# A change to a kernel

A Trainium2 kernel in raw Bass. Each change is traced through the code before it is run; then its result is given, and at the end why.

## The inputs

From the reference program:

~~~python
kernel_name = 'mk_adaln_d2_jaxref_r8_2a34aa'
~~~

The reference program's inputs, by name, type and shape:

~~~text
L0_attn_x: float32 [4, 512, 128]
L0_attn_W_qkv: float32 [128, 384]
L0_attn_W_out: float32 [128, 128]
L0_ffn_w_router: float32 [128, 8]
L0_ffn_w1: float32 [8, 128, 512]
L0_ffn_b1: float32 [8, 512]
L0_ffn_w2: float32 [8, 512, 128]
L0_ffn_b2: float32 [8, 128]
L0_c: float32 [4, 128]
L0_wmod: float32 [128, 768]
L1_attn_Wqkv: float32 [128, 384]
L1_attn_Wproj: float32 [128, 128]
L1_attn_lambda_q1: float32 [64]
L1_attn_lambda_k1: float32 [64]
L1_attn_lambda_q2: float32 [64]
L1_attn_lambda_k2: float32 [64]
L1_ffn_gate_w: float32 [8, 128]
L1_ffn_w1: float32 [8, 448, 128]
L1_ffn_w2: float32 [8, 128, 448]
L1_ffn_w3: float32 [8, 448, 128]
L1_c: float32 [4, 128]
L1_wmod: float32 [128, 768]
~~~

## The kernel

This version passes the check below. Parts that the changes do not touch are left out, as marked.

~~~python
import math
from contextlib import ExitStack
import numpy as np
import concourse.bass as bass
from concourse import mybir
F32 = mybir.dt.float32
BF16 = mybir.dt.bfloat16
I32 = mybir.dt.int32
ALU = mybir.AluOpType
ACT = mybir.ActivationFunctionType
AX = mybir.AxisListType
P = 128
B, T, D = 4, 512, 128
# ... lines 14 to 16 left out
E = 8
# ... lines 18 to 20 left out
class Chain:
    def __init__(self, eng, sem, base=0):
        self.eng, self.sem, self.base, self.n = eng, sem, base, 0
# ... lines 24 to 26 left out
    def wait(self):
        self.eng.wait_ge(self.sem, self.base + self.n)
# ... lines 29 to 47 left out
    return tok.astype(np.float32), np.stack(feat, axis=1).astype(np.float32)
def phase_setup_and_attention0(nc, dram, sb, ps, sem):
    x_sb, mod = sb["x"], sb["mod"]
    PS = ps
    with ExitStack() as ctx:
        def buf(name, shape, dt=F32):
            return ctx.enter_context(nc.sbuf_tensor(name, shape, dt))
        def semaphore(name):
# ... lines 56 to 106 left out
        def _(sp):
# ... lines 108 to 112 left out
            sp.dma_start(sb["ident"][:], dram["ident"]).then_inc(const_in, 16)
# ... lines 114 to 123 left out
        def _(gp):
# ... lines 125 to 127 left out
            gp.wait_ge(pool, 1)
            for b in range(B):
                gp.wait_ge(var_ready, b + 1)
                nc.gpsimd.tensor_tensor(rstd[:, b * NI:(b + 1) * NI], veps[:, b * NI:(b + 1) * NI],
                                        sb["minus_half"][:, 0:NI], ALU.pow).then_inc(rstd_ready, 1)
            for b in range(B):
                gp.wait_ge(q_prod, 2 * b + 2)
                nc.gpsimd.tensor_tensor(qr[:, b, :], qc[:, b, :], qs[:, b, :], ALU.add).then_inc(q_rot, 1)
                gp.wait_ge(k_prod, 2 * b + 2)
                nc.gpsimd.tensor_tensor(kr[:, b], kc[:, b], ks[:, b], ALU.add).then_inc(k_rot, 1)
        @block.vector
        def _(ve):
            ch = Chain(ve, dve)
            def spread_silu(layer):
                ve.wait_ge(silu_done, layer + 1)
                nc.vector.tensor_copy(silu_b[:, layer], silu_c[:, layer, :].unsqueeze(2).to_broadcast([P, B, P])
                                      ).then_inc(silu_spread, 1)
            def finish_mod(layer):
                ve.wait_ge(mod_raw, 2 * B * (layer + 1))
                m = mod[:, layer]
                for part in (SCALE_A, SCALE_B):
                    ch.step(nc.vector.tensor_scalar(m[:, :, part, :], m[:, :, part, :], 1.0, None, ALU.add))
                for n, part in enumerate((GATE_A, GATE_B)):
                    ch.step(nc.vector.scalar_tensor_tensor(gabs[:, layer, :, n], m[:, :, part, :], -1.0,
                                                           m[:, :, part, :], ALU.mult, ALU.max))
                    ch.step(nc.vector.tensor_scalar(gsign[:, layer, :, n], m[:, :, part, :], 0.0, 2.0, ALU.is_ge, ALU.mult))
                ch.wait()
                ch.link(nc.vector.tensor_scalar(gsign[:, layer], gsign[:, layer], 1.0, None, ALU.subtract))
                for n, part in enumerate((GATE_A, GATE_B)):
                    ch.step(nc.vector.scalar_tensor_tensor(m[:, :, part, :], gabs[:, layer, :, n], 0.25,
                                                           gsign[:, layer, :, n], ALU.max, ALU.mult))
                ch.wait()
            spread_silu(0)
            for b in range(B):
# ... lines 162 to 168 left out
                nc.vector.tensor_scalar(veps[:, b * NI:(b + 1) * NI], mv[:, b * NI:(b + 1) * NI, 1], EPS, None,
                                        ALU.add).then_inc(var_ready, 1)
            finish_mod(0)
            for b in range(B):
                ve.wait_ge(rstd_ready, b + 1)
                for t in range(b * NI, (b + 1) * NI):
                    ch.step(nc.vector.tensor_scalar(h[:, t, :], x_sb[:, t, :], mv[:, t, 0:1], rstd[:, t:t + 1],
                                                    ALU.subtract, ALU.mult))
                ch.wait()
                hb = h[:, b * NI:(b + 1) * NI, :]
                ch.link(nc.vector.tensor_tensor(hb, hb, mod[:, 0, b, SCALE_A:SCALE_A + 1, :].to_broadcast([P, NI, D]), ALU.mult))
                nc.vector.tensor_tensor(hb, hb, mod[:, 0, b, SHIFT_A:SHIFT_A + 1, :].to_broadcast([P, NI, D]), ALU.add
                                        ).then_inc(h_ready, 1)
            ve.wait_ge(attn_in, 6 * 16)
            for b in range(B):
                ve.wait_ge(q_mm, b + 1)
                nc.vector.tensor_tensor(qc[:, b, :], PS[:, 0, :], rope_f[:, 0, :], ALU.mult).then_inc(q_prod, 1)
                nc.vector.tensor_tensor(qs[:, b, :], PS[:, 1, :], rope_f[:, 1, :], ALU.mult).then_inc(q_prod, 1)
                ve.wait_ge(k_mm, b + 1)
                for n, dst in enumerate((kc, ks)):
                    nc.vector.tensor_tensor(
                        dst[:, b].rearrange("p i (h d) -> p i h d", d=HD),
                        PS[:, 2:2 + NI, n * D:(n + 1) * D].rearrange("p i (h d) -> p i h d", d=HD),
                        rope_t[:, n].unsqueeze(2).to_broadcast([P, NI, H0, HD]), ALU.mult).then_inc(k_prod, 1)
# ... lines 193 to 200 left out
            for b in range(B):
                ve.wait_ge(k_exp, b + 1)
                nc.vector.scalar_tensor_tensor(k_feat[:, b], kr[:, b], 0.0, ke[:, b], ALU.max, ALU.add).then_inc(kf_ready, 1)
                ve.wait_ge(q_exp, b + 1)
                nc.vector.scalar_tensor_tensor(q_feat[:, b], qr[:, b], 0.0, qe[:, b], ALU.max, ALU.add).then_inc(qf_ready, 1)
            for b in range(B):
                ve.wait_ge(kv_mm, b + 1)
                nc.vector.tensor_tensor(bd[:, b, :], PS[:, 6 + b % 2, 0:D + H0], bdmask[:], ALU.mult).then_inc(bd_ready, 1)
            for b in range(B):
# ... lines 210 to 213 left out
                nc.vector.tensor_tensor(o[:, b].rearrange("p i (h d) -> p i h d", d=HD),
                                        nd[:, :, 0:D].rearrange("p i (h d) -> p i h d", d=HD),
                                        rden[:, b].unsqueeze(3).to_broadcast([P, NI, H0, HD]), ALU.mult).then_inc(o_ready, 1)
            for b in range(B):
                ve.wait_ge(out_mm, b + 1)
                ch.link(nc.vector.tensor_tensor(upd[:, b], PS[:, 6 + b % 2, :].rearrange("p (i d) -> p i d", d=D),
                                                mod[:, 0, b, GATE_A:GATE_A + 1, :].to_broadcast([P, NI, D]), ALU.mult))
                xb = x_sb[:, b * NI:(b + 1) * NI, :]
                nc.vector.tensor_tensor(xb, xb, upd[:, b], ALU.add).then_inc(x_ready, 1)
# ... lines 223 to 225 left out
        def _(ac):
            ac.wait_ge(mod_in, 2 * 16)
            nc.scalar.activation(silu_c[:, 0, :], c_t[:, 0, :], ACT.Silu).then_inc(silu_done, 1)
            nc.scalar.activation(silu_c[:, 1, :], c_t[:, 1, :], ACT.Silu).then_inc(silu_done, 1)
            def evacuate_mod(layer, banks):
                for b in range(B):
                    b0 = banks + 2 * (b % 2)
                    flat = mod[:, layer, b].rearrange("p a d -> p (a d)")
                    ac.wait_ge(mod_mm, B * layer + b + 1)
                    nc.scalar.copy(flat[:, 0:4 * D], PS[:, b0, :]).then_inc(mod_raw, 1)
                    nc.scalar.copy(flat[:, 4 * D:], PS[:, b0 + 1, 0:2 * D]).then_inc(mod_raw, 1)
            evacuate_mod(0, 0)
            for b in range(B):
                ac.wait_ge(ht_mm, b + 1)
                nc.scalar.copy(h_t[:, b, :], PS[:, 6 + b % 2, :]).then_inc(ht_ready, 1)
            ac.wait_ge(ones_ready, 1)
            for b in range(B):
                ac.wait_ge(k_mm, b + 1)
                ac.wait_ge(k_prod, 2 * b + 2)
                nc.scalar.copy(v_one[:, b, :, 0:D], PS[:, 2:2 + NI, 2 * D:3 * D]).then_inc(v_ready, 1)
            for b in range(B):
                ac.wait_ge(k_min, b + 1)
                nc.scalar.activation(ke[:, b], km[:, b], ACT.Exp).then_inc(k_exp, 1)
                ac.wait_ge(q_min, b + 1)
                nc.scalar.activation(qe[:, b], qm[:, b], ACT.Exp).then_inc(q_exp, 1)
            for b in range(B):
                ac.wait_ge(ot_mm, b + 1)
                nc.scalar.copy(o_t[:, b, :], PS[:, 4 + b % 2, :]).then_inc(ot_ready, 1)
            evacuate_mod(1, 0)
        @block.tensor
        def _(pe):
            def mod_products(layer, banks):
                for b in range(B):
                    if b >= 2:
                        pe.wait_ge(mod_raw, 2 * (B * layer + b - 1))
                    b0 = banks + 2 * (b % 2)
                    nc.tensor.matmul(PS[:, b0, :], silu_b[:, layer, b, :], wmod[:, layer, 0:4 * D], start=True, stop=True)
                    nc.tensor.matmul(PS[:, b0 + 1, 0:2 * D], silu_b[:, layer, b, :], wmod[:, layer, 4 * D:],
# ... lines 264 to 268 left out
            for b in range(B):
# ... lines 270 to 272 left out
                for i in range(NI):
                    last = nc.tensor.transpose(PS[:, 6 + b % 2, i * P:(i + 1) * P], h[:, b * NI + i, :], sb["ident"][:])
# ... lines 275 to 309 left out
            for b in range(B):
# ... lines 311 to 313 left out
                for i in range(NI):
                    last = nc.tensor.transpose(PS[:, 4 + b % 2, i * P:(i + 1) * P], o[:, b, i, :], sb["ident"][:])
# ... lines 316 to 331 left out
def phase_experts(nc, dram, sb, ps, layer):
    K = layer + 1
    F = (F0, F1)[layer]
    FC = F // 4
    S = most_tiles(K)
    x_sb, mod, PS, ident = sb["x"], sb["mod"], ps, sb["ident"]
    slots_h, slots_y = dram["slots_h"], dram["slots_y"]
    L = f"{layer}"
    with ExitStack() as ctx:
        def buf(name, shape, dt=F32):
            return ctx.enter_context(nc.sbuf_tensor(name + L, shape, dt))
        def semaphore(name):
            return taken(nc, sb, name + L)
        stats = buf("f_stats", [P, NT, 6])
        mv = buf("f_mv", [P, NT, 2])
        veps = buf("f_veps", [P, NT])
        rstd = buf("f_rstd", [P, NT])
        h = buf("f_h", [P, NT, D])
        h_t = buf("f_ht", [P, NT, P])
        top = buf("f_top", [P, NT])
        shifted = buf("f_shifted", [P, NT, E])
        weight = buf("f_weight", [P, NT, E])
        rest = buf("f_rest", [P, NT, E])
        first = buf("f_first", [P, NT, E])
        best = buf("f_best", [P, K, NT])
        lead = buf("f_lead", [P, NT])
        chosen = buf("f_chosen", [P, K, NT, E])
        member = buf("f_member", [P, NT, E], BF16)
        total = buf("f_total", [P, NT])
        gate = buf("f_gate", [P, K, NT])
        more = buf("f_more", [P, E, 16])
        tiles = buf("f_tiles", [P, E])
        upto = buf("f_upto", [P, E])
        base = buf("f_base", [P, E])
        ones_e = buf("f_ones_e", [P, E])
        place = buf("f_place", [P, NT, E])
        own = buf("f_own", [P, NT, E])
        pos_f = buf("f_pos_f", [P, K, NT])
        pos = buf("f_pos", [P, K, NT], I32)
        past = buf("f_past", [1, S, E])
        eid_f = buf("f_eid_f", [1, S])
        eid = buf("f_eid", [1, S], I32)
# ... lines 374 to 381 stand in the diff
        dve, pool = semaphore("f_dve"), semaphore("f_pool")
        (var_ready, rstd_ready, h_ready, ht_mm, ht_ready, logits_mm, shifted_ready, weight_ready, member_ready,
         ranks_mm, pos_ready, eid_ready, scattered) = (semaphore("f_" + n) for n in (
             "var_ready", "rstd_ready", "h_ready", "ht_mm", "ht_ready", "logits_mm", "shifted_ready", "weight_ready",
             "member_ready", "ranks_mm", "pos_ready", "eid_ready", "scattered"))
        hg_in = [semaphore(f"f_hg_in{q}_") for q in range(2)]
        y_out = [semaphore(f"f_y_out{q}_") for q in range(2)]
        (hgt_mm, hgt_ready, up_mm, hid_ready, hidt_mm, hidt_ready, down_mm, y_ready, sil_ready, x_ready, out_done
         ) = (semaphore("f_" + n) for n in (
             "hgt_mm", "hgt_ready", "up_mm", "hid_ready", "hidt_mm", "hidt_ready", "down_mm", "y_ready", "sil_ready",
# ... lines 392 to 404 stand in the diff
            with sp.Fori(0, S // 2) as k:
# ... lines 406 to 412 stand in the diff
            if layer:
                for b in range(B):
                    sp.wait_ge(x_ready, b + 1)
                    sp.dma_start(dram["out"][b].rearrange("(p i) d -> p i d", i=NI),
                                 x_sb[:, b * NI:(b + 1) * NI, :]).then_inc(out_done, 16)
                sp.wait_ge(out_done, 16 * B)
        @block.gpsimd
        def _(gp):
            for b in range(B):
                gp.wait_ge(var_ready, b + 1)
                nc.gpsimd.tensor_tensor(rstd[:, b * NI:(b + 1) * NI], veps[:, b * NI:(b + 1) * NI],
                                        sb["minus_half"][:, 0:NI], ALU.pow).then_inc(rstd_ready, 1)
            gp.wait_ge(sb["zeroed"], 16)
            gp.wait_ge(pos_ready, 1)
            for k in range(K):
                for t in range(NT):
# ... lines 429 to 434 stand in the diff
                for k in range(K):
                    nc.gpsimd.indirect_dma_start(
                        out=back[:, t, k, :], out_offset=None, in_=slots_y[0:S * P, :],
                        in_offset=bass.IndirectOffsetOnAxis(ap=pos[:, k, t:t + 1], axis=0)).then_inc(back_in[t // NI], 16)
        @block.vector
        def _(ve):
            ch = Chain(ve, dve)
            def wide(ap):
                return ap.unsqueeze(2).to_broadcast([P, NT, E])
            for b in range(B):
                for t in range(b * NI, (b + 1) * NI):
                    ch.step(nc.vector.bn_stats(stats[:, t, :], x_sb[:, t, :]))
                ch.wait()
                for t in range(b * NI, (b + 1) * NI):
                    ch.step(nc.vector.bn_aggr(mv[:, t, :], stats[:, t, :]))
                ch.wait()
                nc.vector.tensor_scalar(veps[:, b * NI:(b + 1) * NI], mv[:, b * NI:(b + 1) * NI, 1], EPS, None,
                                        ALU.add).then_inc(var_ready, 1)
            for b in range(B):
                ve.wait_ge(rstd_ready, b + 1)
                for t in range(b * NI, (b + 1) * NI):
                    ch.step(nc.vector.tensor_scalar(h[:, t, :], x_sb[:, t, :], mv[:, t, 0:1], rstd[:, t:t + 1],
                                                    ALU.subtract, ALU.mult))
                ch.wait()
                hb = h[:, b * NI:(b + 1) * NI, :]
                ch.link(nc.vector.tensor_tensor(hb, hb, mod[:, layer, b, SCALE_B:SCALE_B + 1, :].to_broadcast([P, NI, D]), ALU.mult))
                nc.vector.tensor_tensor(hb, hb, mod[:, layer, b, SHIFT_B:SHIFT_B + 1, :].to_broadcast([P, NI, D]), ALU.add
                                        ).then_inc(h_ready, 1)
            ve.wait_ge(logits_mm, 1)
            logits = PS[:, 2, 0:NT * E].rearrange("p (t e) -> p t e", e=E)
            ch.link(nc.vector.tensor_reduce(top[:], logits, AX.X, ALU.max))
            nc.vector.tensor_tensor(shifted[:], logits, wide(top[:]), ALU.subtract).then_inc(shifted_ready, 1)
# ... lines 467 to 469 left out
            for k in range(K):
                ch.link(nc.vector.tensor_reduce(best[:, k, :], left[:], AX.X, ALU.max))
                ch.link(nc.vector.tensor_tensor(first[:], left[:], wide(best[:, k, :]), ALU.is_ge))
                ch.link(nc.vector.tensor_tensor(first[:], first[:], sb["falling"][:].unsqueeze(1).to_broadcast([P, NT, E]), ALU.mult))
                ch.link(nc.vector.tensor_reduce(lead[:], first[:], AX.X, ALU.max))
                ch.link(nc.vector.tensor_tensor(chosen[:, k], first[:], wide(lead[:]), ALU.is_equal))
                if k + 1 < K:
                    ch.link(nc.vector.scalar_tensor_tensor(rest[:], chosen[:, k], -2.0, left[:], ALU.mult, ALU.add))
                    left = rest
            if K == 1:
                nc.vector.tensor_copy(member[:], chosen[:, 0]).then_inc(member_ready, 1)
                ch.link(nc.vector.tensor_reduce(total[:], weight[:], AX.X, ALU.add))
            else:
                nc.vector.tensor_tensor(member[:], chosen[:, 0], chosen[:, 1], ALU.add).then_inc(member_ready, 1)
                ch.link(nc.vector.tensor_tensor(total[:], best[:, 0, :], best[:, 1, :], ALU.add))
            ch.link(nc.vector.reciprocal(total[:], total[:]))
            for k in range(K):
                ch.step(nc.vector.tensor_tensor(gate[:, k, :], best[:, k, :], total[:], ALU.mult))
            ve.wait_ge(ranks_mm, 1)
            rank = PS[:, 3, 0:NT * E].rearrange("p (t e) -> p t e", e=E)
            count = PS[:, 3, NT * E:(NT + 1) * E]
            table = sb["table"]
            ch.link(nc.vector.tensor_tensor(more[:], count.unsqueeze(2).to_broadcast([P, E, 16]),
                                            table[:, 0:16].unsqueeze(1).to_broadcast([P, E, 16]), ALU.is_gt))
            ch.link(nc.vector.tensor_reduce(tiles[:], more[:], AX.X, ALU.add))
            ch.link(nc.vector.tensor_tensor_scan(upto[:], ones_e[:], tiles[:], 0.0, ALU.mult, ALU.add))
            ch.link(nc.vector.tensor_tensor(base[:], upto[:], tiles[:], ALU.subtract))
            ch.link(nc.vector.tensor_scalar(base[:], base[:], float(P), None, ALU.mult))
            ch.link(nc.vector.tensor_tensor(place[:], rank, base[:].unsqueeze(1).to_broadcast([P, NT, E]), ALU.add))
            for k in range(K):
                ch.link(nc.vector.tensor_tensor(own[:], place[:], chosen[:, k], ALU.mult))
                ch.link(nc.vector.tensor_reduce(pos_f[:, k, :], own[:], AX.X, ALU.add))
            nc.vector.tensor_copy(pos[:], pos_f[:]).then_inc(pos_ready, 1)
            ch.link(nc.vector.tensor_tensor(past[:], table[0:1, 16:16 + S].unsqueeze(2).to_broadcast([1, S, E]),
                                            upto[0:1, :].unsqueeze(1).to_broadcast([1, S, E]), ALU.is_ge))
# ... lines 505 to 545 stand in the diff
                for t in range(b * NI, (b + 1) * NI):
                    if K == 1:
                        ch.step(nc.vector.scalar_tensor_tensor(upd[:, t, :], back[:, t, 0, :], gate[:, 0, t:t + 1], gb,
                                                               ALU.mult, ALU.mult))
                    else:
                        ch.step(nc.vector.tensor_scalar(upd[:, t, :], back[:, t, 0, :], gate[:, 0, t:t + 1], None, ALU.mult))
                if K == 2:
                    ch.wait()
                    for t in range(b * NI, (b + 1) * NI):
                        ch.step(nc.vector.scalar_tensor_tensor(upd[:, t, :], back[:, t, 1, :], gate[:, 1, t:t + 1],
                                                               upd[:, t, :], ALU.mult, ALU.add))
                    ch.wait()
                    ub = upd[:, b * NI:(b + 1) * NI, :]
                    ch.step(nc.vector.tensor_tensor(ub, ub, gb.unsqueeze(1).to_broadcast([P, NI, D]), ALU.mult))
                ch.wait()
                xb = x_sb[:, b * NI:(b + 1) * NI, :]
                nc.vector.tensor_tensor(xb, xb, upd[:, b * NI:(b + 1) * NI, :], ALU.add).then_inc(x_ready, 1)
            ve.wait_ge(x_ready, B)
        @block.scalar
        def _(ac):
            for b in range(B):
                ac.wait_ge(ht_mm, b + 1)
                nc.scalar.copy(h_t[:, b * NI:(b + 1) * NI, :], PS[:, b % 2, :]).then_inc(ht_ready, 1)
            ac.wait_ge(shifted_ready, 1)
# ... lines 570 to 599 stand in the diff
                pe.wait_ge(h_ready, b + 1)
                if b >= 2:
                    pe.wait_ge(ht_ready, b - 1)
                for i in range(NI):
                    last = nc.tensor.transpose(PS[:, b % 2, i * P:(i + 1) * P], h[:, b * NI + i, :], ident[:])
                last.then_inc(ht_mm, 1)
            pe.wait_ge(sb["experts_in"][layer], 16 * sb["experts_loads"][layer])
            for b in range(B):
                pe.wait_ge(ht_ready, b + 1)
                for t in range(b * NI, (b + 1) * NI):
                    last = nc.tensor.matmul(PS[:, 2, t * E:(t + 1) * E], h_t[:, t, :], sb["router"][:, layer, :],
                                            start=True, stop=True)
            last.then_inc(logits_mm, 1)
            pe.wait_ge(member_ready, 1)
            rank = PS[:, 3, 0:(NT + 1) * E].rearrange("p (t e) -> p t e", e=E)
            flat = member[:].rearrange("p t e -> p (t e)")
            nc.tensor.matmul(PS[:, 3, 0:NT * E], sb["below"], flat, start=True, stop=False, skip_group_check=True)
            for t in range(NT):
                last = nc.tensor.matmul(rank[:, t + 1:NT + 1, :], sb["ones"],
                                        member[:, t:t + 1, :].to_broadcast([P, NT - t, E]),
                                        start=False, stop=(t == NT - 1), skip_group_check=True)
# ... lines 621 to 677 stand in the diff
NQ = T // P
CQ, CK = 2 * D // HD, D // 2 // HD
TG = T // KVH
PARTS = 3
ROWS = PARTS * PARTS * HD
LAMBDA_INIT = 0.8 - 0.6 * math.exp(-0.3)
RING = 4
MASKED = -3.0e38
POOL_TOKENS = 32
def query_order():
    return np.arange(P).reshape(2, 2, CQ).transpose(0, 2, 1).reshape(P)
MAX_GRANULES = [(3, [0]), (3, [1]), (3, [2]), (3, [3]), (2, [0]), (2, [1]), (2, [2]), (2, [3]),
                (1, [0, 1]), (1, [2, 3]), (0, [0, 1, 2, 3])]
EXP_TILES = [(0, [0, 1]), (0, [2, 3]), (1, [0, 1]), (1, [2, 3]), (2, [0, 1, 2, 3]), (3, [0, 1, 2, 3])]
NA, NE = len(MAX_GRANULES), len(EXP_TILES)
def phase_attention1(nc, dram, sb, ps):
    x_sb, mod, PS, ident = sb["x"], sb["mod"], ps, sb["ident"]
    with ExitStack() as ctx:
        def buf(name, shape, dt=F32):
            return ctx.enter_context(nc.sbuf_tensor("a_" + name, shape, dt))
        def semaphore(name):
            return taken(nc, sb, "a_" + name)
        wqk = buf("wqk", [P, 3 * D])
        wv = wqk[:, 2 * D + D // 2:]
        wproj = buf("wproj", [P, D])
        ident_b, mask = sb["ident_b"], sb["mask"]
        lams = buf("lams", [1, 4, KVH * HD])
        lprod = buf("lprod", [1, 2, KVH * HD])
        lsum = buf("lsum", [1, 2])
        lexp = buf("lexp", [1, 2])
        one_row = buf("one_row", [1, P])
        coef = buf("coef", [P, 2])
# ... lines 710 to 741 left out
        (at_mm, at_ready, y_mm, y_ready, z_mm, x_ready) = (semaphore(n) for n in (
            "at_mm", "at_ready", "y_mm", "y_ready", "z_mm", "x_ready"))
# ... lines 744 to 755 left out
        with ExitStack() as inner:
            def now(name, shape, dt=F32):
                return inner.enter_context(nc.sbuf_tensor("a_" + name, shape, dt))
# ... lines 759 to 764 left out
            with nc.Block() as block:
# ... lines 766 to 785 left out
                def _(gp):
                    ch = Chain(gp, pool)
                    nc.gpsimd.memset(max_wide[:], 0.0).then_inc(fills, 1)
                    gp.wait_ge(fills, 1)
                    for r in range(RING):
                        nc.gpsimd.memset(k_g[r][64:96, :], 1.0).then_inc(fills, 1)
                    gp.wait_ge(fills, RING + 1)
                    for r in range(2):
                        nc.gpsimd.memset(v_g[r][:], 0.0).then_inc(pool, 1)
                        gp.wait_ge(pool, r + 1)
                        nc.gpsimd.memset(v_g[r][:, :, HD:HD + 1], 1.0).then_inc(fills, 1)
                    ch.n = 2
                    for b in range(B):
                        gp.wait_ge(var_ready, b + 1)
                        nc.gpsimd.tensor_tensor(rstd[:, b * NI:(b + 1) * NI], veps[:, b * NI:(b + 1) * NI],
                                                sb["minus_half"][:, 0:NI], ALU.pow).then_inc(rstd_ready, 1)
                    for b in range(B):
                        q = b % 2
                        gp.wait_ge(split2, 2 * (b + 1))
# ... lines 805 to 808 left out
                def _(ve):
                    ch = Chain(ve, dve)
                    for b in range(B):
# ... lines 812 to 817 left out
                        nc.vector.tensor_scalar(veps[:, b * NI:(b + 1) * NI], mv[:, b * NI:(b + 1) * NI, 1], EPS, None,
                                                ALU.add).then_inc(var_ready, 1)
                    ve.wait_ge(lam_in, 16)
                    ch.link(nc.vector.tensor_tensor(lprod[:], lams[:, 0:2, :], lams[:, 2:4, :], ALU.mult))
                    nc.vector.tensor_reduce(lsum[:], lprod[:], AX.X, ALU.add).then_inc(lam_sum, 1)
                    nc.vector.memset(one_row[:], 1.0).then_inc(lam_sum, 1)
                    def normalise(b):
# ... lines 825 to 828 left out
                        for i in range(NI):
                            t = b * NI + i
                            ch.step(nc.vector.tensor_scalar(h[q][:, i, :], x_sb[:, t, :], mv[:, t, 0:1], rstd[:, t:t + 1],
                                                            ALU.subtract, ALU.mult))
                        ch.wait()
                        ch.link(nc.vector.tensor_tensor(h[q][:], h[q][:], mod[:, 1, b, SCALE_A:SCALE_A + 1, :].to_broadcast([P, NI, D]), ALU.mult))
                        nc.vector.tensor_tensor(h[q][:], h[q][:], mod[:, 1, b, SHIFT_A:SHIFT_A + 1, :].to_broadcast([P, NI, D]),
                                                ALU.add).then_inc(h_ready, 1)
# ... lines 837 to 851 left out
                    for n in range(2):
                        ch.step(nc.vector.tensor_scalar(coef4[:, n, 1:2], coef[:, 0:1], LAMBDA_INIT, -(1.0 - LAMBDA_INIT),
                                                        ALU.add, ALU.mult))
# ... lines 855 to 858 left out
                def _(ac):
                    for b in range(B):
                        q = b % 2
                        ac.wait_ge(ht_mm, b + 1)
                        if b >= 2:
                            ac.wait_ge(v_mm, b - 1)
                        nc.scalar.copy(h_t[q][:].rearrange("f (p i) -> f i p", i=NI),
                                       PS[:, q, :].rearrange("f (i p) -> f i p", i=NI)).then_inc(ht_ready, 1)
                        if b >= 2:
                            ac.wait_ge(parts_out[b - 2], 4 * 16)
                        for n in range(3):
                            rows = P if n < 2 else D // 2
                            if n == 0:
                                ac.wait_ge(q_mm, b + 1)
                            if n == 2:
                                ac.wait_ge(k_mm, b + 1)
                            nc.scalar.copy(part[q][0:rows, 0, n, :], PS[0:rows, 2 + n, :]).then_inc(split1, 1)
                        ac.wait_ge(v_mm, b + 1)
                        nc.scalar.copy(v_sb[q][:], PS[:, 5, 0:NI * D // 2].rearrange("p (i d) -> p i d", i=NI)).then_inc(v_ready, 1)
                        ac.wait_ge(split_r, 3 * (b + 1))
                        for rows, n in areas:
                            nc.scalar.copy(part[q][0:rows, 1, n], rest[q][0:rows, n]).then_inc(split2, 1)
                    ac.wait_ge(lam_sum, 2)
                    nc.scalar.activation(lexp[:], lsum[:], ACT.Exp).then_inc(lam_exp, 1)
                @block.tensor
                def _(pe):
                    def transposed(b):
# ... lines 886 to 889 left out
                        for i in range(NI):
                            last = nc.tensor.transpose(PS[:, q, i * P:(i + 1) * P], h[q][:, i, :], ident[:])
# ... lines 892 to 913 left out
        with ExitStack() as inner:
            prob = [[inner.enter_context(nc.sbuf_tensor(f"a_prob{q}_{kb}", [P, JH, T - kb * P], F32)) for kb in range(NQ)]
                    for q in range(2)]
            with nc.Block() as block:
                def each_group(eng, body):
                    for r in range(RING):
                        body(0, r)
                    with eng.Fori(1, GROUPS // RING - 1) as j:
                        for r in range(RING):
                            body(j, r)
                    for r in range(RING):
                        body(GROUPS // RING - 1, r)
                def past(j, r, n):
                    return not isinstance(j, int) or RING * j + r >= n
                def ahead(j, r, n):
                    return not isinstance(j, int) or RING * j + r + n < GROUPS
# ... lines 930 to 955 left out
                def _(gp):
                    def cut_out(g, keys):
                        b, t0 = g // KVH, g % (2 * KVH) * TG
                        if keys:
                            gp.wait_ge(stage_in[b % 2], 16 * 2 * PARTS * PARTS * (b // 2 + 1))
                            if g >= RING:
                                gp.wait_ge(score_mm, NE * (g - RING + 1))
# ... lines 963 to 967 left out
                        nc.gpsimd.tensor_scalar(dst, src, 1.0, 1.0, ALU.mult, ALU.mult).then_inc(
                            group_ready if keys else group_ready_q, 1)
                    def causal(g, kb):
                        gp.wait_ge(exp_done, NE * g + (2, 4, 5, 6)[kb])
# ... lines 972 to 974 left out
                    gp.wait_ge(fills, RING + 3)
# ... lines 976 to 988 left out
                def _(pe):
# ... lines 990 to 1038 left out
                    def outputs_t(g, mt):
                        pe.wait_ge(o_copied, g)
                        if mt is not None:
# ... lines 1042 to 1044 left out
                        for i in range(NQ):
                            last = nc.tensor.transpose(PS[:, 7, i * P:(i + 1) * P], o_sb[:, i * P:(i + 1) * P], ident[:])
# ... lines 1047 to 1086 left out
                def _(ac):
                    def exponentials(j, r, e):
# ... lines 1089 to 1092 left out
                        if e == 0 and past(j, r, 2):
                            ac.wait_ge(pv_mm, NQ * (g - 1))
                        ac.wait_ge(score_mm, NE * g + e + 1)
# ... lines 1096 to 1106 left out
                    def cut_out(j, r):
                        g = RING * j + r
                        ac.wait_ge(group_ready, g + 1)
                        at = g % (2 * KVH) * (TG // 2) + POOL_TOKENS // 2
                        nc.scalar.copy(
                            q_g[r][0:ROWS, POOL_TOKENS * CQ:].bitcast(I32).rearrange("r (t c) -> r t c", c=CQ),
                            q_st[:].bitcast(I32)[:, :, bass.ds(at, (TG - POOL_TOKENS) // 2)].rearrange("r c t -> r t c")
                        ).then_inc(group_ready_r, 1)
                    def copy_outputs(g, two):
                        ac.wait_ge(pv_mm, NQ * g)
                        if two:
                            ac.wait_ge(ot_mm, g - 1)
                        nc.scalar.copy(o_sb[:], PS[:, 6, :]).then_inc(o_copied, 1)
# ... lines 1120 to 1130 left out
                    each_group(ac, group)
                    copy_outputs(GROUPS, True)
                @block.vector
                def _(ve):
# ... lines 1135 to 1161 left out
                    def normalise(g):
# ... lines 1163 to 1166 left out
                        nc.vector.tensor_tensor(l_inv[:], l_inv[:], coef4[:].rearrange("p a c -> p (a c)").unsqueeze(1)
                                                .to_broadcast([P, NQ, JH]), ALU.mult).then_inc(norm_step, 1)
                        ve.wait_ge(norm_step, 3 * g + 2)
                        nc.vector.tensor_tensor(o_n[:], o_t[:, :, :, 0:HD], l_inv[:].unsqueeze(3).to_broadcast([P, NQ, JH, HD]),
                                                ALU.mult).then_inc(norm_step, 1)
                        ve.wait_ge(norm_step, 3 * g + 3)
                        two = o_n[:].rearrange("p q (h c) d -> p q h c d", c=2)
                        nc.vector.tensor_tensor(attn[:, :, bass.ds(g * 2 * HD, 2 * HD)].rearrange("p q (h d) -> p q h d", d=HD),
                                                two[:, :, :, 0, :], two[:, :, :, 1, :], ALU.add).then_inc(o_done, 1)
# ... lines 1176 to 1197 left out
        with ExitStack() as inner:
# ... lines 1199 to 1201 left out
            with nc.Block() as block:
                @block.tensor
                def _(pe):
                    for b in range(B):
# ... lines 1206 to 1208 left out
                        for i in range(NQ):
                            last = nc.tensor.transpose(PS[:, q, i * P:(i + 1) * P], attn[:, i, b * D:(b + 1) * D], ident[:])
                        last.then_inc(at_mm, 1)
                    for b in range(B):
                        q = b % 2
                        pe.wait_ge(at_ready, b + 1)
                        if b >= 2:
                            pe.wait_ge(y_ready, b - 1)
# ... lines 1217 to 1220 left out
                    for b in range(B):
                        q = b % 2
                        pe.wait_ge(y_ready, b + 1)
# ... lines 1224 to 1229 left out
                def _(ac):
                    for b in range(B):
                        q = b % 2
                        ac.wait_ge(at_mm, b + 1)
                        if b >= 2:
                            ac.wait_ge(y_mm, b - 1)
                        nc.scalar.copy(at[q][:], PS[:, q, :]).then_inc(at_ready, 1)
                def residual(ve, b):
                    ve.wait_ge(z_mm, b + 1)
                    nc.vector.tensor_tensor(upd[:, b], PS[:, 4 + b % 2, :].rearrange("p (i d) -> p i d", i=NI),
                                            mod[:, 1, b, GATE_A:GATE_A + 1, :].to_broadcast([P, NI, D]), ALU.mult).then_inc(upd_ready, 1)
                    ve.wait_ge(upd_ready, b + 1)
                    xb = x_sb[:, b * NI:(b + 1) * NI, :]
                    nc.vector.tensor_tensor(xb, xb, upd[:, b], ALU.add).then_inc(x_ready, 1)
                @block.vector
                def _(ve):
                    for b in range(B):
# ... lines 1247 to 1250 left out
                        nc.vector.tensor_copy(y[q][:], PS[:, 2 + q, :].rearrange("p (i d) -> p i d", i=NI)).then_inc(y_ready, 1)
# ... lines 1252 to 1255 left out
def load_experts0(nc, dram, sb):
    with nc.Block() as block:
        @block.sync
        def _(sp):
# ... lines 1260 to 1262 left out
            sp.dma_start(sb["b1"][:], dram["b1_0"].unsqueeze(0).to_broadcast([P, E, F0])).then_inc(done, 16)
            sp.dma_start(sb["b2"][:], dram["b2_0"].unsqueeze(0).to_broadcast([P, E, D])).then_inc(done, 16)
# ... lines 1265 to 1274 left out
def build(nc, dram, upto=9):
    with ExitStack() as ctx:
        sb = {
            "x": ctx.enter_context(nc.sbuf_tensor("x_sb", [P, NT, D], F32)),
            "mod": ctx.enter_context(nc.sbuf_tensor("mod", [P, 2, B, 6, D], F32)),
            "ident": ctx.enter_context(nc.sbuf_tensor("ident", [P, P], F32)),
            "minus_half": ctx.enter_context(nc.sbuf_tensor("minus_half", [P, NT], F32)),
        }
        def keep(name, shape, dt=F32):
            return ctx.enter_context(nc.sbuf_tensor(name, shape, dt))
# ... lines 1285 to 1305 left out
        ps = ctx.enter_context(nc.psum_tensor("banks", [P, 8, 512], F32))
# ... lines 1307 to 1309 left out
        if upto >= 2:
            with ExitStack() as inner:
                def now(name, shape):
                    return inner.enter_context(nc.sbuf_tensor(name, shape, F32))
                sb["w_up"][0] = [now("w1_0", [P, E, F0])]
                sb["w_down"][0] = now("w2_0", [P, E, 4, D])
                sb["b1"], sb["b2"] = now("b1_0", [P, E, F0]), now("b2_0", [P, E, D])
# ... lines 1317 to 1328 left out
def layouts(inputs):
# ... lines 1330 to 1336 left out
    out = {
# ... lines 1338 to 1345 left out
        "ident": np.eye(P, dtype=np.float32),
# ... lines 1347 to 1361 left out
SCRATCH = {
    "slots_h": ((most_tiles(2) + 2) * P, D), "slots_y": (most_tiles(2) * P, D),
# ... lines 1364 to 1366 left out
def kernel(**inputs):
# ... lines 1368 to 1371 left out
    dram = {k: nc.dram_tensor(f"in_{k}", v.shape, mybir.dt.from_np(v.dtype), kind="ExternalInput").ap()
            for k, v in arrays.items()}
    for k, shape in SCRATCH.items():
        dram[k] = nc.dram_tensor(f"scratch_{k}", shape, BF16 if k in SPLIT else F32).ap()
    dram["out"] = nc.dram_tensor("out", (B, T, D), F32, kind="ExternalOutput").ap()
    build(nc, dram)
    result = run_bass_kernel_spmd(nc, [{f"in_{k}": v for k, v in arrays.items()}], core_ids=[0])
    return result.results[0]["out"]
~~~

## The check

Each version is built for the chip and then run in the instruction-level simulator with its race detector on. The run must end, and the outputs must be finite and agree with the reference within bounds. A version can fail by a data race, a semaphore race, a deadlock, NaN or inf, wrong values, a read of memory that it has not written, or a refusal by the build. The simulator fills memory that was never written with NaN and refuses most reads of bytes that still belong to an earlier tile. The race detector takes semaphore waits and drains, with what follows from them, as order. Queue order serves between TensorE's matmuls and transposes, except in the row-tile case below; on another engine it does not order a compute instruction's write after an earlier compute instruction's read, whatever the distance. It also counts as data races, when nothing orders them, two engines on one PSUM bank and 32-partition quadrant, reads included; two matmuls from different row tiles of one tiling mode into one bank and quadrant; and two Pool instructions in which different Q7 cores both read or both write the same 16 partitions, the cores being counted from each operand's start partition. A wait on an engine's compute instruction covers its earlier compute instructions. Most reads of SBUF or PSUM bytes last written under another tensor's name are refused, padding included.

## Change 1, to the kernel above

~~~diff
--- before.py
+++ after.py
@@ -374,8 +374,8 @@
         hg = [buf(f"f_hg{q}_", [P, D]) for q in range(2)]
         hgt = [buf(f"f_hgt{q}_", [P, P]) for q in range(2)]
         hid = [buf(f"f_hid{q}_", [P, F]) for q in range(2)]
-        sil = buf("f_sil", [P, F]) if layer else None
-        hidt = buf("f_hidt", [P, 4, P])
+        sil = [buf(f"f_sil{q}_", [P, F]) for q in range(2)] if layer else None
+        hidt = [buf(f"f_hidt{q}_", [P, 4, P]) for q in range(2)]
         y = [buf(f"f_y{q}_", [P, D]) for q in range(2)]
         back = buf("f_back", [P, NT, K, D])
         upd = buf("f_upd", [P, NT, D])
@@ -392,13 +392,18 @@
              "x_ready", "out_done"))
         back_in = [semaphore(f"f_back_in{b}_") for b in range(B)]
         block = ctx.enter_context(nc.Block())
+        def since(s, n):
+            return not isinstance(s, int) or s >= n
+        def over_tiles(eng, body):
+            for s in range(4):
+                body(s, s % 2)
+            with eng.Fori(2, S // 2) as k:
+                for q in range(2):
+                    body(2 * k + q, q)
         @block.sync
         def _(sp):
             def load(s, q):
                 sp.dma_start(hg[q][:], slots_h[bass.ds(s * P, P), :]).then_inc(hg_in[q], 16)
-            def store(s, q):
-                sp.wait_ge(y_ready, s + 1)
-                sp.dma_start(slots_y[bass.ds(s * P, P), :], y[q][:]).then_inc(y_out[q], 16)
             sp.wait_ge(scattered, 16 * K * NT)
             load(0, 0)
             load(1, 1)
@@ -406,7 +411,6 @@
                 for q in range(2):
                     sp.wait_ge(hgt_mm, 2 * k + q + 1)
                     load(2 * k + q + 2, q)
-                    store(2 * k + q, q)
             for q in range(2):
                 sp.wait_ge(y_out[q], 16 * (S // 2))
                 sp.wait_ge(hg_in[q], 16 * (S // 2 + 1))
@@ -429,6 +433,10 @@
                     nc.gpsimd.indirect_dma_start(
                         out=slots_h[0:S * P, :], out_offset=bass.IndirectOffsetOnAxis(ap=pos[:, k, t:t + 1], axis=0),
                         in_=h[:, t, :], in_offset=None).then_inc(scattered, 16)
+            with gp.Fori(0, S // 2) as k:
+                for q in range(2):
+                    gp.wait_ge(y_ready, 2 * k + q + 1)
+                    gp.dma_start(slots_y[bass.ds((2 * k + q) * P, P), :], y[q][:]).then_inc(y_out[q], 16)
             for q in range(2):
                 gp.wait_ge(y_out[q], 16 * (S // 2))
             for t in range(NT):
@@ -505,41 +513,41 @@
             ch.link(nc.vector.tensor_reduce(eid_f[:], past[:], AX.X, ALU.add))
             nc.vector.tensor_scalar(eid[:], eid_f[:], float(E - 1), None, ALU.min).then_inc(eid_ready, 1)
             ve.wait_ge(eid_ready, 1)
-            def hidden(s, q, e):
-                up = PS[:, 4 + 2 * q, 0:F]
+            def hidden(s, q):
+                if since(s, 2):
+                    ve.wait_ge(hidt_mm, s - 1)
                 if layer:
                     ve.wait_ge(sil_ready, s + 1)
-                    nc.vector.tensor_tensor(hid[q][:], PS[:, 5 + 2 * q, 0:F], sil[:], ALU.mult).then_inc(hid_ready, 1)
+                    nc.vector.tensor_tensor(hid[q][:], PS[:, 5 + 2 * q, 0:F], sil[q][:], ALU.mult).then_inc(hid_ready, 1)
                 else:
                     ve.wait_ge(up_mm, s + 1)
-                    nc.vector.tensor_tensor(hid[q][:], up, sb["b1"][:, bass.ds(e, 1), :].rearrange("p a f -> p (a f)"),
-                                            ALU.add).then_inc(hid_ready, 1)
-            def result(s, q, e, in_flight):
+                    bias = sb["b1"][:, bass.ds(expert(s), 1), :].rearrange("p a f -> p (a f)")
+                    nc.vector.tensor_tensor(hid[q][:], PS[:, 4 + 2 * q, 0:F], bias, ALU.add).then_inc(hid_ready, 1)
+            def result(s, q, stores):
                 ve.wait_ge(down_mm, s + 1)
-                if in_flight is not None:
-                    ve.wait_ge(y_out[q], in_flight)
+                if stores is not None:
+                    ve.wait_ge(y_out[q], 16 * stores)
                 if layer:
-                    nc.vector.tensor_copy(y[q][:], PS[:, 2, 0:D]).then_inc(y_ready, 1)
+                    nc.vector.tensor_copy(y[q][:], PS[:, 2 + q, 0:D]).then_inc(y_ready, 1)
                 else:
-                    nc.vector.tensor_tensor(y[q][:], PS[:, 2, 0:D], sb["b2"][:, bass.ds(e, 1), :].rearrange("p a d -> p (a d)"),
-                                            ALU.add).then_inc(y_ready, 1)
+                    bias = sb["b2"][:, bass.ds(expert(s), 1), :].rearrange("p a d -> p (a d)")
+                    nc.vector.tensor_tensor(y[q][:], PS[:, 2 + q, 0:D], bias, ALU.add).then_inc(y_ready, 1)
             def expert(s):
-                return None if layer else ve.value_load(eid[0:1, bass.ds(s, 1)], min_val=0, max_val=E - 1)
-            e0 = expert(0)
-            hidden(0, 0, e0)
-            hidden(1, 1, expert(1))
-            result(0, 0, e0, None)
-            hidden(2, 0, expert(2))
-            result(1, 1, expert(1), None)
-            hidden(3, 1, expert(3))
-            result(2, 0, expert(2), 16)
-            with ve.Fori(2, S // 2) as k:
-                s = 2 * k
-                hidden(s, 0, expert(s))
-                result(s - 1, 1, expert(s - 1), 16 * (k - 1))
-                hidden(s + 1, 1, expert(s + 1))
-                result(s, 0, expert(s), 16 * k)
-            result(S - 1, 1, expert(S - 1), 16 * (S // 2 - 1))
+                return ve.value_load(eid[0:1, bass.ds(s, 1)], min_val=0, max_val=E - 1)
+            for s in range(4):
+                hidden(s, s % 2)
+                if s >= 2:
+                    result(s - 2, s % 2, None)
+            hidden(4, 0)
+            result(2, 0, 1)
+            hidden(5, 1)
+            result(3, 1, 1)
+            with ve.Fori(3, S // 2) as k:
+                for q in range(2):
+                    hidden(2 * k + q, q)
+                    result(2 * k + q - 2, q, k - 1)
+            for q in range(2):
+                result(S - 2 + q, q, S // 2 - 1)
             for b in range(B):
                 ve.wait_ge(back_in[b], 16 * K * NI)
                 gb = mod[:, layer, b, GATE_B, :]
@@ -570,30 +578,29 @@
             nc.scalar.activation(weight[:], shifted[:], ACT.Exp).then_inc(weight_ready, 1)
             def rows_t(s, q):
                 ac.wait_ge(hgt_mm, s + 1)
+                if since(s, 2):
+                    ac.wait_ge(up_mm, s - 1)
                 nc.scalar.copy(hgt[q][:], PS[:, 0, 0:P]).then_inc(hgt_ready, 1)
-            def gated(s, q, before):
+            def gated(s, q):
+                ac.wait_ge(up_mm, s + 1)
+                if since(s, 2):
+                    ac.wait_ge(hid_ready, s - 1)
+                nc.scalar.activation(sil[q][:], PS[:, 4 + 2 * q, 0:F], ACT.Silu).then_inc(sil_ready, 1)
+            def hidden_t(s, q):
+                ac.wait_ge(hidt_mm, s + 1)
+                if since(s, 2):
+                    ac.wait_ge(down_mm, s - 1)
+                nc.scalar.activation(hidt[q][0:FC, :, :], PS[0:FC, 1, :].rearrange("p (c n) -> p c n", c=4),
+                                     ACT.Copy if layer else ACT.Relu).then_inc(hidt_ready, 1)
+            def tile(s, q):
+                rows_t(s + 1, 1 - q)
                 if layer:
-                    ac.wait_ge(up_mm, s + 1)
-                    if before:
-                        ac.wait_ge(hid_ready, s)
-                    nc.scalar.activation(sil[:], PS[:, 4 + 2 * q, 0:F], ACT.Silu).then_inc(sil_ready, 1)
-            def hidden_t(s):
-                ac.wait_ge(hidt_mm, s + 1)
-                nc.scalar.activation(hidt[0:FC, :, :], PS[0:FC, 1, :].rearrange("p (c n) -> p c n", c=4),
-                                     ACT.Copy if layer else ACT.Relu).then_inc(hidt_ready, 1)
+                    gated(s, q)
+                if since(s, 1):
+                    hidden_t(s - 1, 1 - q)
             rows_t(0, 0)
-            gated(0, 0, False)
-            rows_t(1, 1)
-            hidden_t(0)
-            gated(1, 1, True)
-            rows_t(2, 0)
-            hidden_t(1)
-            with ac.Fori(1, S // 2) as k:
-                for q in range(2):
-                    s = 2 * k + q
-                    gated(s, q, True)
-                    rows_t(s + 1, 1 - q)
-                    hidden_t(s)
+            over_tiles(ac, tile)
+            hidden_t(S - 1, 1)
         @block.tensor
         def _(pe):
             for b in range(B):
@@ -621,57 +628,55 @@
             last.then_inc(ranks_mm, 1)
             w_up, w_down = sb["w_up"][layer], sb["w_down"][layer]
             def rows_t(s, q, loads):
-                pe.wait_ge(hg_in[q], loads)
-                if not (isinstance(s, int) and s == 0):
+                pe.wait_ge(hg_in[q], 16 * loads)
+                if since(s, 1):
                     pe.wait_ge(hgt_ready, s)
                 nc.tensor.transpose(PS[:, 0, 0:P], hg[q][:], ident[:]).then_inc(hgt_mm, 1)
-            def up(s, q, e, before):
+            def up(s, q):
                 pe.wait_ge(hgt_ready, s + 1)
-                if before is not None:
-                    pe.wait_ge(hid_ready, before)
+                if since(s, 2):
+                    pe.wait_ge(hid_ready, s - 1)
+                e = expert(s)
                 for n, w in enumerate(w_up):
                     last = nc.tensor.matmul(PS[:, 4 + 2 * q + n, 0:F], hgt[q][:],
                                             w[:, bass.ds(e, 1), :].rearrange("p a f -> p (a f)"), start=True, stop=True)
                 last.then_inc(up_mm, 1)
-            def hidden_t(s, q, before):
+            def hidden_t(s, q):
                 pe.wait_ge(hid_ready, s + 1)
-                if before:
+                if since(s, 1):
                     pe.wait_ge(hidt_ready, s)
                 for c in range(4):
                     last = nc.tensor.transpose(PS[0:FC, 1, c * P:(c + 1) * P], hid[q][:, c * FC:(c + 1) * FC], ident[:])
                 last.then_inc(hidt_mm, 1)
-            def down(s, e, before):
+            def down(s, q):
                 pe.wait_ge(hidt_ready, s + 1)
-                if before:
-                    pe.wait_ge(y_ready, s)
+                if since(s, 2):
+                    pe.wait_ge(y_ready, s - 1)
+                e = expert(s)
                 for c in range(4):
-                    last = nc.tensor.matmul(PS[:, 2, 0:D], hidt[0:FC, c, :],
+                    last = nc.tensor.matmul(PS[:, 2 + q, 0:D], hidt[q][0:FC, c, :],
                                             w_down[0:FC, bass.ds(e, 1), c, :].rearrange("p a d -> p (a d)"),
                                             start=(c == 0), stop=(c == 3))
                 last.then_inc(down_mm, 1)
             def expert(s):
                 return pe.value_load(eid[0:1, bass.ds(s, 1)], min_val=0, max_val=E - 1)
+            def tile(s, q, loads):
+                rows_t(s + 1, 1 - q, loads)
+                up(s, q)
+                if since(s, 1):
+                    hidden_t(s - 1, 1 - q)
+                if since(s, 2):
+                    down(s - 2, q)
             pe.wait_ge(eid_ready, 1)
-            e0, e1 = expert(0), expert(1)
-            rows_t(0, 0, 16)
-            up(0, 0, e0, None)
-            rows_t(1, 1, 16)
-            hidden_t(0, 0, False)
-            up(1, 1, e1, None)
-            down(0, e0, False)
-            rows_t(2, 0, 32)
-            hidden_t(1, 1, True)
-            with pe.Fori(1, S // 2) as k:
-                s = 2 * k
-                up(s, 0, expert(s), s - 1)
-                down(s - 1, expert(s - 1), True)
-                rows_t(s + 1, 1, 16 * (k + 1))
-                hidden_t(s, 0, True)
-                up(s + 1, 1, expert(s + 1), s)
-                down(s, expert(s), True)
-                rows_t(s + 2, 0, 16 * (k + 2))
-                hidden_t(s + 1, 1, True)
-            down(S - 1, expert(S - 1), True)
+            rows_t(0, 0, 1)
+            for s in range(4):
+                tile(s, s % 2, (s + 1) // 2 + 1)
+            with pe.Fori(2, S // 2) as k:
+                for q in range(2):
+                    tile(2 * k + q, q, k + q + 1)
+            hidden_t(S - 1, 1)
+            down(S - 2, 0)
+            down(S - 1, 1)
 QH, KVH = 32, 8
 JH = QH // KVH
 GROUPS = B * KVH
~~~

### Trace

1. Hunks in order.
- `sil` becomes two `[P, F]` buffers (layer 1 only), `hidt` two `[P, 4, P]`.
- `since` and `over_tiles` are added: four unrolled tiles, then `Fori(2, S // 2)`.
- SP loses `store`. Pool gains a loop that waits `y_ready` and stores `y[q]` to `slots_y`, adding to `y_out[q]`.
- Vector: `hidden` waits `hidt_mm`; `result` reads bank `2 + q` and lags by two tiles.
- ScalarE: `rows_t`, `gated` and `hidden_t` get distance-two waits, in the order `tile`.
- TensorE: order `rows_t(s+1)`, `up(s)`, `hidden_t(s-1)`, `down(s-2)`; `down` writes bank `2 + q`.

2. Space and names. `hidt` adds 4·128·4 = 2048 bytes per partition. `sil` adds 4F, at most 2 KiB because `PS[:, 4 + 2 * q, 0:F]` must fit one bank. The total cannot be formed from printed lines and the growth is small. In every branch `hidt[q][0:FC]` is written by ScalarE before `down` reads the same rows, and `sil[q][:]` is written whole by `gated`. On Vector, `expert` is defined after `hidden`, but is called only afterwards, and only in the layer 0 branches.

3. Load counts. TensorE begins `rows_t(0, 0, 1)`. `tile(s, s % 2, (s + 1) // 2 + 1)` gives tile 1: 1, tile 2: 2, tile 3: 2, tile 4: 3. In the loop, k=2, q=0 handles tile 5 in buffer 1 with k+q+1 = 3, since tiles 1, 3, 5 are three loads. q=1 handles tile 6 in buffer 0 with 4: tiles 0, 2, 4, 6. The last trip is tile S in buffer 0 with S/2+1, and SP ends with `load(S, 0)` and `load(S+1, 1)`, so the count exists. `slots_h` has two spare tiles for that. Can two loads be in flight on one `hg_in[q]`? `load(2k+q+2, q)` follows `hgt_mm >= 2k+q+1`, that is, the transpose that already waited for the previous load. Only one is in flight, which also protects `hg[q]` from an overwrite.

4. Bank 0 and `hgt`. `rows_t(s)` on TensorE waits `hgt_ready >= s`, so tile s−1 has left bank 0. ScalarE's `rows_t(s)` waits `hgt_mm >= s+1` and `up_mm >= s-1`. For s=2 that is `up_mm >= 1`: up(0) has read `hgt[0]`. Tiles 0 and 1 are first writes and skip it. Before the loop, bank 0 held transposes of `h`; TensorE waited all four `ht_ready` before `rows_t(0, 0, 1)`.

5. Banks 4 to 7 and `sil`. `up(s)` waits `hid_ready >= s-1`, reached by hidden(s−2). In layer 0 that is the Vector read of bank 4+2q itself. In layer 1 it is the read of bank 5+2q, and that instruction waited `sil_ready >= s-1`, so ScalarE's read of bank 4+2q is covered too. `gated(s)` waits `hid_ready >= s-1` before overwriting `sil[q]`, whose last reader is hidden(s−2). ScalarE and Vector reading together use different banks, 4+2q against 5+2q of any tile. So neither the data nor the banks collide.

6. `hid` and bank 1. Vector `hidden(s)` waits `hidt_mm >= s-1`: tile s−2's transposes have read `hid[q]`. TensorE's `hidden_t(s-1, 1-q)` waits `hid_ready >= s` and `hidt_ready >= s-1`; the latter is the copy of tile s−2 from bank 1. For s=1 the second wait is skipped, and bank 1 was then free since `ht_ready` reached 4.

7. `hidt` and banks 2, 3. ScalarE `hidden_t(s)` waits `down_mm >= s-1`, so tile s−2's matmuls have read `hidt[q]`. `down(s)` waits `hidt_ready >= s+1` and `y_ready >= s-1`, so result(s−2) has read bank 2+q. Is bank 3 still holding ranks when down(1) writes it? Vector's reads of `rank` and `count` precede `eid`, and TensorE passes `pe.wait_ge(eid_ready, 1)`; by the check a wait on an engine's compute instruction covers its earlier compute instructions. The logits in bank 2 are covered alike. The accumulation flags hold: the PSUM page of the Trainium skill says a `first_mm` clears the bank's bits, and each bank has one open group, with `start=(c == 0)`.

8. Stores. Vector `result(s-2, q, stores)`: tiles 0 and 1 take None, and `y` is fresh. `result(2,0,1)` waits `y_out[0] >= 16`, the store of tile 0; `result(3,1,1)` the store of tile 1. Loop k=3 gives result(4,0,2), two earlier stores 0 and 2. k=S/2−1 gives result(S−4, 0, S/2−2). The tail waits S/2−1 for tiles S−2 and S−1. All match. Could increments of two stores mix? The DMA page of the Trainium skill warns that two DMAs sharing a semaphore can fill each other's count. Here store s needs `y_ready >= s+1`, whose instruction waited for the full count of store s−2, so one is in flight per `y_out[q]`.

9. The Pool loop. `gp.wait_ge(y_ready, 2 * k + q + 1)` follows Vector's write of `y[q]`. The destination rows are disjoint, `(2k+q)*P`. It is a plain F32 SBUF to DRAM copy, which Pool may issue. The gathers still follow both `y_out[q] >= 16*(S//2)` waits. SP keeps its own waits for these totals. Pool reaches the loop once its scatters are issued, and those need nothing from stores.

10. Deadlock, at a middle tile s=10.
- TensorE: rows_t(11) needs ScalarE copy 10, from ScalarE tile 9. up(10) needs copy 10 and hidden(8). hidden_t(9) needs hidden(9) and copy-out 8. down(8) needs copy-out 8 and result(6).
- ScalarE: rows_t(11) needs transpose 11 and up(9); gated(10) needs up(10) and hidden(8); hidden_t(9) needs TensorE's hidden_t(9) and down(7), from tile 9.
- Vector: hidden(9), after result(6), needs gated(9) and hidt_mm of 7; result(7) then needs down(7).

Copy-out 8 sits in ScalarE tile 9, which needs hidden_t(8) of TensorE tile 9. result(6) needs down(6) from TensorE tile 8. Every need points to an earlier tile or an earlier place in the same one, so no cycle forms.

11. Ends. TensorE finishes tile S−1 with hidden_t(S−2) and down(S−3), then hidden_t(S−1,1), down(S−2,0), down(S−1,1). ScalarE ends tile S−1 with rows_t(S,0) and hidden_t(S−2,0), then hidden_t(S−1,1). Vector's loop ends with hidden(S−1) and result(S−3), then the two results. Vector meets down(S−2) only after hidden(S−1), which is issued earlier. The unrolled front needs S at least 6; with 2048 tokens in tiles of 128, S is at least 16. `most_tiles` itself is left out.

12. Expert indices. `up(s)` and `down(s)` each load `eid[s]` after `eid_ready`; Vector does so for b1 and b2 with the same s. Vector's layer 0 now has 4+2+4+4+2 = 16 loads against 11 before, TensorE 12 against 7. How registers are freed is not printed, and this leaves a small risk.

13. Weighing. No unordered access, count mismatch or cycle was found. The riskiest new access is `down` into bank 3 and the reused bank `2 + q`; `pe.wait_ge(y_ready, s - 1)`, with `eid_ready` for the first use, closes it. The forecast is a pass, with register use as the remaining doubt.

Verdict before the run: it passes the check (chance of passing: 87 in 100).

### Result

The version passed the check.

## Why change 1 passed

A near version failed with a data race:

~~~text
PsumBankConflict: PSUM bank conflict (core 0): Activation READ(banks) and the earlier PE WRITE(banks) both use PSUM bank 0, partitions 0-31, and nothing orders them: the earlier instruction is PE instruction #171 and engine Activation is only synchronized with PE instructions through #170.
Prior Instruction I-1413 :  PE Matmult wait:S[f_hg_in1_0]>=16 out=[dt.float32@banks_set+128:[[4096, 128], [1, 128]]] in=[dt.float32@ident_set:[[128, 128], [1, 128]], dt.float32@f_hg1_0_set:[[128, 128], [1, 128]]] start_tensor_calc=True stop_tensor_calc=True is_transpose=True tile_size=(128, 128) tile_position=(0, 0)  update:S[f_hgt_mm0]++1
[cut]
~~~

From that version to this one:

~~~diff
--- before.py
+++ after.py
@@ -405,7 +405,4 @@
             def load(s, q):
                 sp.dma_start(hg[q][:], slots_h[bass.ds(s * P, P), :]).then_inc(hg_in[q], 16)
-            def store(s, q):
-                sp.wait_ge(y_ready, s + 1)
-                sp.dma_start(slots_y[bass.ds(s * P, P), :], y[q][:]).then_inc(y_out[q], 16)
             sp.wait_ge(scattered, 16 * K * NT)
             load(0, 0)
@@ -415,5 +412,4 @@
                     sp.wait_ge(hgt_mm, 2 * k + q + 1)
                     load(2 * k + q + 2, q)
-                    store(2 * k + q, q)
             for q in range(2):
                 sp.wait_ge(y_out[q], 16 * (S // 2))
@@ -438,4 +434,8 @@
                         out=slots_h[0:S * P, :], out_offset=bass.IndirectOffsetOnAxis(ap=pos[:, k, t:t + 1], axis=0),
                         in_=h[:, t, :], in_offset=None).then_inc(scattered, 16)
+            with gp.Fori(0, S // 2) as k:
+                for q in range(2):
+                    gp.wait_ge(y_ready, 2 * k + q + 1)
+                    gp.dma_start(slots_y[bass.ds((2 * k + q) * P, P), :], y[q][:]).then_inc(y_out[q], 16)
             for q in range(2):
                 gp.wait_ge(y_out[q], 16 * (S // 2))
@@ -581,5 +581,5 @@
                 if since(s, 2):
                     ac.wait_ge(up_mm, s - 1)
-                nc.scalar.copy(hgt[q][:], PS[:, 0, q * P:(q + 1) * P]).then_inc(hgt_ready, 1)
+                nc.scalar.copy(hgt[q][:], PS[:, 0, 0:P]).then_inc(hgt_ready, 1)
             def gated(s, q):
                 ac.wait_ge(up_mm, s + 1)
@@ -630,7 +630,7 @@
             def rows_t(s, q, loads):
                 pe.wait_ge(hg_in[q], 16 * loads)
-                if since(s, 2):
-                    pe.wait_ge(hgt_ready, s - 1)
-                nc.tensor.transpose(PS[:, 0, q * P:(q + 1) * P], hg[q][:], ident[:]).then_inc(hgt_mm, 1)
+                if since(s, 1):
+                    pe.wait_ge(hgt_ready, s)
+                nc.tensor.transpose(PS[:, 0, 0:P], hg[q][:], ident[:]).then_inc(hgt_mm, 1)
             def up(s, q):
                 pe.wait_ge(hgt_ready, s + 1)
~~~

The easiest place to break is PSUM bank 0, where every tile's `rows_t` transpose lands and from which ScalarE copies every tile out. In this version TensorE's `rows_t` has `if since(s, 1):` and `pe.wait_ge(hgt_ready, s)`, so tile s is transposed only after ScalarE has copied tile s−1. ScalarE's `ac.wait_ge(hgt_mm, s + 1)` orders the other direction.

The near version gave the two buffers separate 128-column ranges of bank 0, `q * P:(q + 1) * P`, and relaxed the wait to `hgt_ready` at s−1 from s = 2. Tile 1's transpose then had no wait on ScalarE's copy of tile 0. The message fits exactly: PE #171 writes `banks_set+128` from `f_hg1_0` after `f_hg_in1_0` reaches 16, and Activation is synchronized only through #170. The Activation instruction is cut from the message; it is likely the copy of tile 0.

The columns are disjoint, but the check counts two engines on one bank and 32-partition quadrant as a race. The PSUM page of the Trainium skill states the same granularity and measured errors at disjoint columns on trn2. Moving the stores to Pool also differs between the versions, but the message does not concern it.

The trace in hindsight. The forecast was right. Step 4 decided it: it took bank 0 through `hgt_ready >= s` and noted that tile s−1 has left the bank, which is the order the near version lacked. Step 13 ranked bank 3 as the riskiest access instead of bank 0; that is a ranking, and bank 3 is closed as step 7 says. The load counts, store counts and the 16 and 12 index loads recount correctly. The result settles step 12's doubt about registers and step 2's unformed space total for this build. Step 11's bound on S rests on `most_tiles`, which is left out.

To carry over. When a software pipeline is deepened, check each PSUM buffer by bank and quadrant, not by columns: if two tiles share a bank and quadrant, the TensorE write of tile s and the other engine's read of tile s−1 must be ordered, even at disjoint columns; here the write waits for the read.
